# A change to a kernel

A Trainium2 kernel in raw Bass. Each change is traced through the code before it is run; then its result is given, and at the end why.

## The inputs

From the reference program:

~~~python
kernel_name = 'mk_seq_postln_d1_jaxref_r4_d74a36'
~~~

The reference program's inputs, by name, type and shape:

~~~text
L0_attn_x: float32 [4, 2048, 256]
L0_attn_W1q: float32 [256, 256]
L0_attn_b1q: float32 [256]
L0_attn_W2q: float32 [256, 256]
L0_attn_b2q: float32 [256]
L0_attn_W1k: float32 [256, 256]
L0_attn_b1k: float32 [256]
L0_attn_W2k: float32 [256, 256]
L0_attn_b2k: float32 [256]
L0_attn_W1v: float32 [256, 256]
L0_attn_b1v: float32 [256]
L0_attn_W2v: float32 [256, 256]
L0_attn_b2v: float32 [256]
L0_attn_ln_w: float32 [256]
L0_attn_ln_b: float32 [256]
L0_ffn_ln_gamma: float32 [256]
L0_ffn_ln_beta: float32 [256]
L0_ffn_mu: float32 [256, 16, 16]
L0_ffn_scale: float32 [1]
L0_ffn_w1: float32 [16, 256, 64]
L0_ffn_b1: float32 [16, 64]
L0_ffn_w2: float32 [16, 64, 256]
L0_ffn_b2: float32 [16, 256]
~~~

## The kernel

This version passes the check below. Parts that the changes do not touch are left out, as marked.

~~~python
from contextlib import ExitStack
import concourse.bass as bass
from concourse import mybir
F32 = mybir.dt.float32
F32R = mybir.dt.float32r
ALU = mybir.AluOpType
ACT = mybir.ActivationFunctionType
P = 128
GT = 4
LN_EPS = 1e-5
NORM_EPS = 1e-12
BANK = 512
def build(nc, x, xT, W1q, b1q, W2qT_b, W1k, b1k, W2kT_b, W1v, b1v, W2v, b2v, ln_w, ln_b,
          gamma, beta, mu, scale, w1, b1, w2, b2, out):
    B, T, D = x.shape
    _, E, S = mu.shape
    H = w1.shape[2]
    ES = E * S
    KB = D // P
    SB = ES // P
    TILES = B * T // P
    GROUPS = TILES // GT
    GB = GROUPS // B
    TB = TILES // B
# ... lines 25 to 31 left out
    with top:
# ... lines 33 to 36 left out
        bank = [top.enter_context(nc.psum_tensor(f"bank{i}", [P, BANK], F32)) for i in range(8)]
        x1_all = sb("x1_all", [P, TILES, D])
        r2_all = sb("r2_all", [P, TILES])
        ident = sb("ident", [P, P])
# ... lines 41 to 96 left out
        z_ready = sem("z_ready")
        out_ps = bank[6:8]
        def out_tile(c):
            return out_ps[c // 2][:, (c % 2) * D:(c % 2 + 1) * D]
        def out_pair(r):
            return out_ps[r][:, :].rearrange("p (t d) -> p t d", t=2)
        def pair_statistics(dve, a, r):
# ... lines 104 to 106 left out
            nc.vector.tensor_scalar(ve_o[:, 2 * r:2 * r + 2],
                                    st_o[:, r, :].rearrange("p (t s) -> p t s", s=3)[:, :, 2],
                                    1.0 / D, LN_EPS * SCORE_DIV2, ALU.mult, ALU.add).then_inc(o_ve, 1)
        def weight_out(a, c):
            mean = st_o[:, c // 2, 3 * (c % 2) + 1:3 * (c % 2) + 2]
            nc.vector.scalar_tensor_tensor(out=out_tile(c), in0=out_tile(c), scalar=mean, in1=lnw_rows[:, :],
                                           op0=ALU.subtract, op1=ALU.mult).then_inc(o_weighted, 1)
        def add_out(dve, a, c):
# ... lines 115 to 119 left out
            nc.vector.scalar_tensor_tensor(out=z, in0=out_tile(c), scalar=rs_o[:, c:c + 1], in1=z,
                                           op0=ALU.mult, op1=ALU.add).then_inc(z_ready, 1)
        def z_summed(dve, a, r):
            dve.wait_ge(r2_ready, a + 1)
            dve.wait_ge(z_ready, GT * a + 2 * r + 2 + GT)
# ... lines 125 to 127 left out
        def invert_o(pool, a, r):
            pool.wait_ge(o_ve, 2 * a + r + 1)
            pair = slice(2 * r, 2 * r + 2)
            pool.tensor_tensor(rs_o[:, pair], ve_o[:, pair], minus_half[:, pair], ALU.pow).then_inc(o_rs, 1)
        def pair_moments(st):
            return st.rearrange("p r (t s) -> p (r t) s", s=3)
        def z_deviation(dve, a, p):
# ... lines 135 to 137 left out
            nc.vector.tensor_scalar(ve_z[:, p, :], pair_moments(st_z[:, p, :, :])[:, :, 2], 1.0 / D, LN_EPS,
                                    ALU.mult, ALU.add).then_inc(z_ve, 1)
# ... lines 140 to 153 left out
        def invert_x1(pool, a, p):
            pool.wait_ge(z_rs, a + 1)
            pool.tensor_tensor(vinv[:, :], r_z[:, p, :], r_z[:, p, :], ALU.mult).then_inc(z_vinv, 1)
            pool.wait_ge(z_vinv, a + 1)
            pool.tensor_tensor(var_x1[:, :], var_z[:, p, :], vinv[:, :], ALU.mult).then_inc(x1_var, 1)
            pool.wait_ge(x1_var, a + 1)
            pool.tensor_tensor(ve_x1[:, :], var_x1[:, :], eps_cols[:, :], ALU.add).then_inc(x1_ve, 1)
# ... lines 161 to 163 left out
        def scale_tokens(k, q):
            for t in range(GT):
                tile = GT * k + t
                nc.vector.scalar_tensor_tensor(
                    out=xn[q][:, t, 0:D], in0=x1_all[:, bass.ds(tile, 1), :].rearrange("p o d -> p (o d)"),
                    scalar=r2_all[:, bass.ds(tile, 1)], in1=g_rows[:, :],
                    op0=ALU.mult, op1=ALU.mult).then_inc(tok_scaled, 1)
        def add_beta(engine, k, q):
            engine.wait_ge(tok_scaled, GT * k + GT)
            engine.tensor_tensor(xn[q][:, :, 0:D], xn[q][:, :, 0:D],
                               b_rows[:, :].unsqueeze(1).to_broadcast([P, GT, D]), ALU.add).then_inc(xn_ready, 1)
# ... lines 175 to 196 left out
        def round_xnT(act, k, q):
            act.wait_ge(xnT_done, k + 1)
            for kb in range(KB):
                nc.scalar.copy(xnT_hi[q % 2][:, kb, :], xnT_ps[kb][:, :]).then_inc(xnT_rounded, 1)
        def split_xnT(dve, k, q):
            for kb in range(KB):
                dve.wait_ge(xnT_rounded, KB * k + kb + 1)
                nc.vector.tensor_tensor(xnT_lo[q % 2][:, kb, :], xnT_ps[kb][:, :],
                                        xnT_hi[q % 2][:, kb, :].bitcast(F32), ALU.subtract).then_inc(xnT_split, 1)
        with ExitStack() as attn:
            def asb(name, shape, dt=F32):
                return sb(name, shape, dt, attn)
            def asem(name):
                return sem(name, attn)
            KC = D + 2
# ... lines 212 to 218 left out
            v_tok = xn_all[:, 2 * quarter:2 * quarter + GT * D].rearrange("p (t d) -> p t d", t=GT)
            k_tok = xn_all[:, 4 * quarter - GT * KC:4 * quarter].rearrange("p (t d) -> p t d", t=GT)
            w_hi = asb("w_hi", [P, 4, KB, D], F32R)
            w_lo = asb("w_lo", [P, 4, KB, D], F32R)
            m_hi = asb("m_hi", [P, KB, KC], F32R)
# ... lines 224 to 236 stand in the diff
            kT = asb("kT", [P, KB, GTOK])
            hq = asb("hq", [P, KB, GTOK])
            v_hi = asb("v_hi", [P, GT, D], F32R)
            v_lo = asb("v_lo", [P, GT, D], F32R)
            ktok_hi = asb("ktok_hi", [P, GT, D], F32R)
            ktok_lo = asb("ktok_lo", [P, GT, D], F32R)
            masked_hi = asb("masked_hi", [P, GT, P], F32R)
            masked_lo = asb("masked_lo", [P, GT, P], F32R)
            state_hi = asb("state_hi", [P, KB, D], F32R)
            state_lo = asb("state_lo", [P, KB, D], F32R)
            warm = asb("warm", [P, GT])
            mu_in = asb("mu_in", [P, KB, ES])
# ... lines 249 to 254 left out
            ones = asb("ones", [P, P])
# ... lines 256 to 282 left out
            masks_ready = asem("masks_ready")
# ... lines 284 to 296 left out
            b2k_spread = asem("b2k_spread")
            ku_done = asem("ku_done")
# ... lines 299 to 309 stand in the diff
            v_split = asem("v_split")
            kT_done = asem("kT_done")
# ... lines 312 to 320 left out
            state_split = asem("state_split")
            WK1, WQ1, WV1, WV2 = range(4)
# ... lines 323 to 329 stand in the diff
            K_SLOT, V_SLOT = 0, 3
            def q_slot(j):
# ... lines 332 to 334 left out
            tail_hi = [state_hi, h_hi[:, K_SLOT, :, 0:D], h_hi[:, K_SLOT, :, D:2 * D], h_hi[:, V_SLOT, :, 0:D]]
            tail_lo = [state_lo, h_lo[:, K_SLOT, :, 0:D], h_lo[:, K_SLOT, :, D:2 * D], h_lo[:, V_SLOT, :, 0:D]]
# ... lines 337 to 379 left out
                    sp.wait_ge(xb_ready, 2 * g)
                    load_x(g)
# ... lines 382 to 388 stand in the diff
                pool.memset(eps_cols[:, :], LN_EPS)
                pool.memset(warm[:, :], 0.0).then_inc(warm_blank, 1)
                pool.memset(ve_x1[:, :], 0.0).then_inc(ident_blank, 1)
# ... lines 392 to 399 stand in the diff
                        pool.tensor_tensor(xT_lo[:, kb, :], xT_in[:, kb, :], xT_hi[:, kb, :].bitcast(F32),
                                           ALU.subtract).then_inc(x_split, 1)
                def add_ln_b(g):
                    pool.wait_ge(x_loaded, 16 * (g + 1))
                    if isinstance(g, int) and g == 0:
                        pool.wait_ge(rows_loaded, 16 * 3)
                    for r in range(2):
                        xp = x1_all[:, bass.ds(g * GT + 2 * r, 2), :]
                        pool.tensor_tensor(xp, xp, lnb_rows[:, :].unsqueeze(1).to_broadcast([P, 2, D]),
                                           ALU.add).then_inc(xb_ready, 1)
                def split_hv(g, m):
                    pool.wait_ge(h_rounded, 6 * g + 4 + m + 1)
                    pool.tensor_tensor(h_lo[:, V_SLOT, m, :], hv[:, m, :], h_hi[:, V_SLOT, m, :].bitcast(F32),
                                       ALU.subtract).then_inc(hv_split, 1)
                def split_ktok(g, m):
                    pool.wait_ge(ktok_rounded, 2 * g + m + 1)
                    pair = slice(2 * m, 2 * m + 2)
                    pool.tensor_tensor(ktok_lo[:, pair, :], k_tok[:, pair, 0:D], ktok_hi[:, pair, :].bitcast(F32),
                                       ALU.subtract).then_inc(ktok_split, 1)
                def split_v(g, m):
                    pool.wait_ge(v_rounded, 2 * g + m + 1)
# ... lines 421 to 426 stand in the diff
                        invert_norms(pool, 0, 0, minus_half[:, :])
                        add_beta(pool, 1, 1)
                        invert_x1(pool, a - 1, j % 2)
                        return
                    if project:
                        add_ln_b(g)
                        split_hv(g, 0)
# ... lines 434 to 439 stand in the diff
                        else:
                            add_beta(pool, 0, 0)
                        split_ktok(g, 0)
                    if attend:
                        invert_o(pool, a, 1)
# ... lines 445 to 451 stand in the diff
                            invert_x1(pool, a, (j - 1) % 2)
# ... lines 453 to 457 left out
            def _(act):
# ... lines 459 to 464 left out
                def round_x(g):
# ... lines 466 to 469 left out
                    for kb in range(KB):
                        if first:
                            act.wait_ge(first_loaded[kb], 16)
                        nc.scalar.copy(xT_hi[:, kb, :], xT_in[:, kb, :]).then_inc(x_rounded, 1)
                def hidden(g, j, n, m):
                    job = (HK, HQ, HV)[n][m]
                    act.wait_ge(hidden_done, 6 * g + job + 1)
                    ps = job_bank(j, job)[:, :]
                    nc.scalar.activation(h_hi[:, h_slot(j, n), m, :], ps, ACT.Gelu, bias=bias(n, m))
                    exact = (ps, hq[:, m, :], hv[:, m, :])[n]
                    nc.scalar.activation(exact, ps, ACT.Gelu, bias=bias(n, m)).then_inc(h_rounded, 1)
                def round_m():
                    act.wait_ge(m_done, 1)
                    for kb in range(KB):
                        nc.scalar.copy(m_hi[:, kb, :], m_ps[kb][:, 0:KC]).then_inc(m_rounded, 1)
                def round_ktok(g):
# ... lines 486 to 502 stand in the diff
                    nc.scalar.copy(v_hi[:, pair, :], v_tok[:, pair, :]).then_inc(v_rounded, 1)
                def round_masked(g):
                    act.wait_ge(scores_masked, g + 1)
                    nc.scalar.copy(masked_hi[:, :, :], scores_ps[:, :].rearrange("p (c n) -> p c n", c=GT)
                                   ).then_inc(masked_rounded, 1)
                def round_state(ba, i, to=state_hi):
                    act.wait_ge(state_updated, CB * ba + i)
                    nc.scalar.copy(to[:, :, :], state_halves).then_inc(state_rounded, 1)
                def copy_moe_biases():
                    act.wait_ge(moe_turned, 1)
                    nc.scalar.copy(b1T[:, :], scores_ps[:, 0:PAIRS]).then_inc(moe_ready, 1)
                    nc.scalar.copy(b2T[:, :, :], scores_ps[:, E:3 * E].rearrange("p (k e) -> p k e", k=KB)
# ... lines 515 to 518 left out
                def body(g, j, ba, attend=True, project=True, settle=True, more=True):
                    a, ja = g - 1, (j - 1) % GB
                    if not attend:
                        round_x(0)
                        act.wait_ge(bias_turned, 1)
                        nc.scalar.copy(bias_col[:, :], scores_ps[:, 0:3 * KB]).then_inc(bias_ready, 1)
                        act.wait_ge(bias_ready, 1)
                    if not project:
# ... lines 527 to 537 stand in the diff
                        return
                    def follow(c):
# ... lines 540 to 547 stand in the diff
                        round_masked(a)
                    hidden(g, j, WQ1, 0)
                    if not attend:
                        round_m()
# ... lines 552 to 557 stand in the diff
                    hidden(g, j, WV1, 1)
                    if not attend:
                        square_mu()
                    if more:
                        round_x(g + 1)
                    if attend:
                        follow(2)
                        if settle:
                            apply_z(act, a - 1, (ja - 1) % 2, range(GT))
                        follow(3)
                    round_ktok(g)
# ... lines 569 to 577 stand in the diff
                nc.scalar.activation(warm[:, :], warm[:, :], ACT.Gelu).then_inc(table_warm, 1)
                act.wait_ge(table_warm, 1)
# ... lines 580 to 582 left out
            def _(pe):
                def split3(ps, w, xs, start, stop, shared=False):
                    nc.tensor.matmul(ps, w[0], xs[0], start=start, stop=False, skip_group_check=shared)
                    nc.tensor.matmul(ps, w[0], xs[1], start=False, stop=False, skip_group_check=shared)
                    return nc.tensor.matmul(ps, w[1], xs[0], start=False, stop=stop, skip_group_check=shared)
                def first_hidden():
                    ws = [[(w_hi[:, WK1, kb, m * P:(m + 1) * P], w_lo[:, WK1, kb, m * P:(m + 1) * P])
                           for m in range(2)] for kb in range(KB)]
                    ps = [job_bank(0, HK[m])[:, :] for m in range(2)]
# ... lines 592 to 607 left out
                def hidden(g, j, n, m):
# ... lines 609 to 614 left out
                    if not first:
                        if job == 0:
                            pe.wait_ge(v_biased, 2 * g - 1)
# ... lines 618 to 621 left out
                        if job == 3:
                            pe.wait_ge(v_biased, 2 * g)
# ... lines 624 to 628 left out
                    for kb in range(KB):
                        last = split3(job_bank(j, job)[:, :], (w_hi[:, n, kb, cols], w_lo[:, n, kb, cols]),
                                      (xT_hi[:, kb, :], xT_lo[:, kb, :]), kb == 0, kb == KB - 1)
                    last.then_inc(hidden_done, 1)
                def fold_weights():
# ... lines 634 to 639 left out
                    pe.wait_ge(b2k_spread, KB)
                    for kb in range(KB):
# ... lines 642 to 652 stand in the diff
                        pe.wait_ge(m_split, KB)
                    toks = slice(t * P, (t + 1) * P)
                    for kb in range(KB):
                        last = split3(job_bank(j, K2[t])[:, 0:KC], (h_hi[:, K_SLOT, kb, toks], h_lo[:, K_SLOT, kb, toks]),
                                      (m_hi[:, kb, :], m_lo[:, kb, :]), kb == 0, kb == KB - 1)
                    last.then_inc(k_done, 1)
                def project_v(g, j, m):
                    if isinstance(g, int) and g == 0:
# ... lines 661 to 677 left out
                def scores(a, chunks):
                    if chunks[0] == 0:
                        if not (isinstance(a, int) and a == 0):
# ... lines 681 to 683 left out
                    for c in chunks:
                        toks = slice(c * P, (c + 1) * P)
                        for kb in range(KB):
                            last = nc.tensor.matmul(scores_ps[:, toks], kT[:, kb, toks], hq[:, kb, toks],
# ... lines 688 to 701 stand in the diff
                        pe.wait_ge(masked_split, a + 1)
                    if c % 2 == 0:
                        pe.wait_ge(v_split, 2 * a + c // 2 + 1)
                    return split3(out_tile(c), (masked_hi[:, c, :], masked_lo[:, c, :]),
                                  (v_hi[:, c, :], v_lo[:, c, :]), start, stop, shared=True)
                def update_state(a, c, first):
# ... lines 708 to 710 left out
                    for kb in range(KB):
                        for n, (w, r) in enumerate(((ktok_hi, v_hi), (ktok_hi, v_lo), (ktok_lo, v_hi))):
                            last = nc.tensor.matmul(state_halves[:, kb, :], w[:, c, kb * P:(kb + 1) * P], r[:, c, :],
# ... lines 714 to 755 stand in the diff
                    pe.wait_ge(kT_ready, KB * a + 1)
                    turn_xn(pe, 0, 0)
# ... lines 758 to 787 left out
                def sum_mu_squares():
                    pe.wait_ge(mu_squared, 1)
                    pe.wait_ge(ku_ready, 1)
                    for sblk in range(SB):
                        for kb in range(KB):
                            last = nc.tensor.matmul(state_ps[:, sblk:sblk + 1], mu_sq[:, kb, sblk * P:(sblk + 1) * P],
                                                    ones[:, 0:1], start=(kb == 0), stop=(kb == KB - 1))
                    last.then_inc(mu_summed, 1)
                def body(g, j, ba, attend=True, project=True, settle=True, more=True):
                    a, ja = g - 1, (j - 1) % GB
                    p = q_slot(j - 1)
                    opening = attend and not settle
                    if not project:
# ... lines 801 to 807 stand in the diff
                        hidden(g, j, WK1, 0)
                        hidden(g, j, WK1, 1)
# ... lines 810 to 833 left out
                    if attend:
                        chunk(a, ja, ba, 3, p)
# ... lines 836 to 842 left out
                        sum_mu_squares()
                pe.wait_ge(masks_ready, 1)
# ... lines 845 to 850 stand in the diff
                masked = scores_ps[:, :].rearrange("p (c n) -> p c n", c=GT)
                def bias(n, m):
                    return bias_col[:, KB * n + m:KB * n + m + 1]
                def split_weight(n):
# ... lines 855 to 857 left out
                    nc.vector.tensor_tensor(w_lo[:, n, :, :], w_in[:, n, :, :], w_hi[:, n, :, :].bitcast(F32),
                                            ALU.subtract).then_inc(w_split, 1)
                def split_first_x():
                    for kb in range(KB):
                        dve.wait_ge(x_rounded, kb + 1)
                        nc.vector.tensor_tensor(xT_lo[:, kb, :], xT_in[:, kb, :],
                                                xT_hi[:, kb, :].bitcast(F32), ALU.subtract).then_inc(x_split, 1)
                def split_h(g, j, n, m):
# ... lines 866 to 868 left out
                    nc.vector.tensor_tensor(h_lo[:, h_slot(j, n), m, :], exact,
                                            h_hi[:, h_slot(j, n), m, :].bitcast(F32),
                                            ALU.subtract).then_inc(hkq_split, 1)
                def spread_b2k():
                    dve.wait_ge(fold_loaded, 16 * 2)
                    for kb in range(KB):
                        nc.vector.tensor_scalar(b2k_wide[:, kb, :], ones[:, :], w2k_in[:, kb, D:D + 1], None,
                                                ALU.mult).then_inc(b2k_spread, 1)
                def split_m():
                    for kb in range(KB):
                        dve.wait_ge(m_rounded, kb + 1)
                        nc.vector.tensor_tensor(m_lo[:, kb, :], m_ps[kb][:, 0:KC], m_hi[:, kb, :].bitcast(F32),
                                                ALU.subtract).then_inc(m_split, 1)
# ... lines 882 to 884 left out
                def bias_k(g, j, t):
                    dve.wait_ge(k_done, GT * g + t + 1)
                    if isinstance(g, int) and g == 0:
# ... lines 888 to 897 stand in the diff
                    dve.wait_ge(v_done, 2 * g + m + 1)
                    nc.vector.tensor_tensor(v_tok[:, 2 * m:2 * m + 2, :],
# ... lines 900 to 910 stand in the diff
                    dve.wait_ge(masked_rounded, g + 1)
                    nc.vector.tensor_tensor(masked_lo[:, :, :], masked, masked_hi[:, :, :].bitcast(F32),
                                            ALU.subtract).then_inc(masked_split, 1)
                def split_state(ba, i, hi=state_hi, lo=state_lo):
                    dve.wait_ge(state_rounded, CB * ba + i)
                    nc.vector.tensor_tensor(lo[:, :, :], state_halves, hi[:, :, :].bitcast(F32), ALU.subtract
# ... lines 917 to 921 left out
                def mu_factors():
                    nc.vector.tensor_scalar(shift[:, :], scale_col[:, :], -1.0, None, ALU.mult).then_inc(scale_neg, 1)
# ... lines 924 to 926 left out
                    nc.vector.tensor_scalar(mu_fac[:, :], mu_inv[:, :], scale_col[:, :], None,
                                            ALU.mult).then_inc(mu_scaled, 1)
                    dve.wait_ge(mu_scaled, 1)
                    for sblk in range(SB):
                        nc.vector.tensor_scalar(mu_diag[:, sblk, :], ident[:, :], mu_fac[:, sblk:sblk + 1], None,
                                                ALU.mult).then_inc(mu_spread, 1)
                def mu_units():
                    dve.wait_ge(mu_rows, 1)
                    nc.vector.tensor_tensor(mu_unit[:, :, :], mu_in[:, :, :],
                                            state_ps[:, 0:ES].unsqueeze(1).to_broadcast([P, KB, ES]),
                                            ALU.mult).then_inc(mu_united, 1)
# ... lines 938 to 940 left out
                    nc.vector.tensor_tensor(mu_lo[:, :, :], mu_unit[:, :, :], mu_hi[:, :, :].bitcast(F32),
                                            ALU.subtract).then_inc(mu_ready, 1)
                def body(g, j, ba, attend=True, project=True, settle=True, more=True):
                    a, ja = g - 1, (j - 1) % GB
                    p = ja % 2
                    def follow(c):
                        i = GT * ja + c + 1
                        if i < TB:
                            split_state(ba, i)
# ... lines 950 to 955 left out
                    if attend:
# ... lines 957 to 969 stand in the diff
                        pair_statistics(dve, a, 0)
                        follow(1)
# ... lines 972 to 978 left out
                    if attend:
                        follow(2)
# ... lines 981 to 986 left out
                    if attend:
                        follow(3)
# ... lines 989 to 994 left out
                    if attend:
# ... lines 996 to 1002 stand in the diff
                    else:
                        floor_mu()
                def last_body(a, ba):
                    ja, p = (GB - 1), (GB - 1) % 2
                    def tail_state(c):
                        split_state(ba, GT * ja + c, tail_hi[c], tail_lo[c])
# ... lines 1009 to 1016 left out
                    scale_tokens(2, 2)
# ... lines 1018 to 1023 stand in the diff
                split_weight(WV2)
# ... lines 1025 to 1041 left out
        with ExitStack() as moe:
# ... lines 1043 to 1109 left out
            def _(sp):
# ... lines 1111 to 1113 left out
                sp.wait_ge(tile_folded, TILES + TB)
# ... lines 1115 to 1123 left out
            def _(pool):
# ... lines 1125 to 1145 left out
                pool.wait_ge(tile_folded, TILES + TB)
                for w in range(2):
                    pool.memset(hs_blank[w], 0.0).then_inc(hs_blanked, 1)
                def add_residual(k):
                    pool.wait_ge(mix_scaled, k + 1)
                    yk = y[k % GB][:, SUMMED, 0:D]
                    pool.tensor_tensor(yk, yk, x1_all[:, GT * k + SUMMED, :], ALU.add).then_inc(y_added, 1)
# ... lines 1153 to 1160 left out
            def _(act):
                def exps(b, t):
                    q = t // GT % GB
                    act.wait_ge(logits_done, TB * b + t + 1)
                    act.wait_ge(xinv_ready, GB * b + t // GT + 1)
                    nc.scalar.activation(e_tok[:, t % 4, :], log_ps[t % 2][:, 0:ES], ACT.Exp, bias=shift[:, :],
                                         scale=xinv[:, q, t % GT:t % GT + 1],
                                         accum_out=rsum[:, bass.ds(TB * b + t, 1)]).then_inc(e_ready, 1)
# ... lines 1169 to 1223 left out
            def _(pe):
                def logits(b, t):
# ... lines 1226 to 1229 left out
                    pe.wait_ge(e_ready, TB * b + t + 1)
                    ps = log_ps[t % 2][:, 0:ES]
                    for kb in range(KB):
                        hi, lo = xnT_hi[q % 2][:, kb, toks], xnT_lo[q % 2][:, kb, toks]
# ... lines 1234 to 1237 left out
                def fold(b, t):
                    q = t // GT
                    pe.wait_ge(e_ready, TB * b + t + 3)
                    pe.wait_ge(eT_ready, TB * b + t + 1)
                    if t < 2:
                        pe.wait_ge(z_ready, TILES + GT - 2 + 2 * t)
# ... lines 1244 to 1280 left out
                for r in range(PAIRS):
                    ps = bank[2 + r // 4][:, (r % 4) * P:(r % 4 + 1) * P]
# ... lines 1283 to 1289 left out
                for half in range(2):
                    pe.wait_ge(hs_ready, half + 1)
                    for db in range(KB):
                        ps = bank[(4, 0)[db] + half]
# ... lines 1294 to 1320 left out
            def _(dve):
                def copy_eT(b, t):
                    dve.wait_ge(eT_done, TB * b + t + 1)
# ... lines 1324 to 1350 left out
                def normalise_slots(b):
                    dve.wait_ge(tile_folded, TB * b + 2 * TB)
                    for s in range(SB):
                        nc.vector.reciprocal(colinv[:, s:s + 1], fold_ps[s][:, D:D + 1]).then_inc(colinv_ready, 1)
                    for s in range(SB):
                        dve.wait_ge(colinv_ready, SB * b + s + 1)
                        nc.vector.tensor_scalar(slot_in[:, s, :], fold_ps[s][:, 0:D], colinv[:, s:s + 1], None,
                                                ALU.mult).then_inc(slot_in_ready, 1)
# ... lines 1359 to 1381 left out
                for half in range(2):
                    dve.wait_ge(hs_done, half + 1)
                    pairs = slice(half * PAIRS // 2, (half + 1) * PAIRS // 2)
                    for w in range(2):
                        rows = slice(w * H, (w + 1) * H)
                        ps = bank[2 + half][rows, :].rearrange("p (r b e s) -> p r b e s", b=B, e=2, s=S)
                        nc.vector.tensor_tensor(hs_block[w][:, pairs, :, :], ps[:, :, :, w, :],
                                                b1T[rows, pairs].unsqueeze(2).unsqueeze(3).to_broadcast(
                                                    [H, PAIRS // 2, B, S]), ALU.add).then_inc(hs_biased, 1)
# ... lines 1391 to 1462 left out
~~~

## The check

Each version is built for the chip and then run in the instruction-level simulator with its race detector on. The run must end, and the outputs must be finite and agree with the reference within bounds. A version can fail by a data race, a semaphore race, a deadlock, NaN or inf, wrong values, a read of memory that it has not written, or a refusal by the build. The simulator fills memory that was never written with NaN and refuses most reads of bytes that still belong to an earlier tile. The race detector takes semaphore waits and drains, with what follows from them, as order. Queue order serves between TensorE's matmuls and transposes, except in the row-tile case below; on another engine it does not order a compute instruction's write after an earlier compute instruction's read, whatever the distance. It also counts as data races, when nothing orders them, two engines on one PSUM bank and 32-partition quadrant, reads included; two matmuls from different row tiles of one tiling mode into one bank and quadrant; and two Pool instructions in which different Q7 cores both read or both write the same 16 partitions, the cores being counted from each operand's start partition. A wait on an engine's compute instruction covers its earlier compute instructions. Most reads of SBUF or PSUM bytes last written under another tensor's name are refused, padding included.

## Change 1, to the kernel above

~~~diff
--- before.py
+++ after.py
@@ -224,13 +224,15 @@
             m_lo = asb("m_lo", [P, KB, KC], F32R)
             b2k_wide = asb("b2k_wide", [P, KB, P])
             ku_rows = asb("ku_rows", [P, KC])
-            gam_hi = asb("gam_hi", [P, GT], F32R)
-            gam_lo = asb("gam_lo", [P, GT], F32R)
+            v_sum = asb("v_sum", [P, GT, D])
+            vsum_hi = asb("vsum_hi", [P, GT, D], F32R)
+            vsum_lo = asb("vsum_lo", [P, GT, D], F32R)
+            ones_r = asb("ones_r", [P, P], F32R)
             bias_rows = asb("bias_rows", [3 * KB, P])
             bias_col = asb("bias_col", [P, 3 * KB])
             b2v_rows = asb("b2v_rows", [P, D])
             lnb_rows = asb("lnb_rows", [P, D])
-            causal = asb("causal", [P, GT, P])
+            causal = asb("causal", [P, P])
             xT_hi, xT_lo = xnT_hi[0], xnT_lo[0]
             h_hi = asb("h_hi", [P, 4, KB, GTOK], F32R)
             h_lo = asb("h_lo", [P, 4, KB, GTOK], F32R)
@@ -299,11 +301,10 @@
             ku_ready = asem("ku_ready")
             k_done = asem("k_done")
             k_biased = asem("k_biased")
-            gam_rounded = asem("gam_rounded")
-            gam_split = asem("gam_split")
-            out_marked = asem("out_marked")
-            carried = asem("carried")
-            preloaded = asem("preloaded")
+            v_summed = asem("v_summed")
+            vsum_rounded = asem("vsum_rounded")
+            vsum_split = asem("vsum_split")
+            ones_rounded = asem("ones_rounded")
             v_done = asem("v_done")
             v_biased = asem("v_biased")
             v_rounded = asem("v_rounded")
@@ -323,7 +324,6 @@
             HK, HQ, HV, K2, V2, KT = (0, 1), (2, 3), (4, 5), (6, 7, 8, 9), (10, 13), (11, 12)
             JOBS = 14
             CB = TB - 1
-            PB = TB - 2
             scores_ps, state_ps = bank[4], bank[5]
             m_ps, ku_ps = (scores_ps, state_ps), bank[3]
             state_halves = state_ps[:, :].rearrange("p (k d) -> p k d", k=KB)
@@ -382,7 +382,7 @@
             @block.gpsimd
             def _(pool):
                 pool.memset(ident[:, :], 0.0)
-                pool.memset(causal[:, :, :], 1.0)
+                pool.memset(causal[:, :], 1.0)
                 pool.memset(minus_half[:, :], -0.5)
                 pool.memset(ones[:, :], 1.0)
                 pool.memset(n2[:, :, :], 0.0).then_inc(n2_ready, 1)
@@ -392,8 +392,8 @@
                 pool.wait_ge(ident_blank, 1)
                 pool.affine_select(out=ident[:, :], in_=ident[:, :], compare_op=ALU.not_equal, fill=1.0,
                                    base=0, pattern=[[-1, P]], channel_multiplier=1)
-                pool.affine_select(out=causal[:, :, :], in_=causal[:, :, :], compare_op=ALU.is_ge, fill=0.0,
-                                   base=0, pattern=[[0, GT], [1, P]], channel_multiplier=-1).then_inc(masks_ready, 1)
+                pool.affine_select(out=causal[:, :], in_=causal[:, :], compare_op=ALU.is_ge, fill=0.0,
+                                   base=0, pattern=[[1, P]], channel_multiplier=-1).then_inc(masks_ready, 1)
                 def split_x(g):
                     for kb in range(KB):
                         pool.wait_ge(x_rounded, KB * g + kb + 1)
@@ -421,6 +421,11 @@
                     pair = slice(2 * m, 2 * m + 2)
                     pool.tensor_tensor(v_lo[:, pair, :], v_tok[:, pair, :], v_hi[:, pair, :].bitcast(F32),
                                        ALU.subtract).then_inc(v_split, 1)
+                def split_vsum(g, m):
+                    pool.wait_ge(vsum_rounded, 2 * g + m + 1)
+                    pair = slice(2 * m, 2 * m + 2)
+                    pool.tensor_tensor(vsum_lo[:, pair, :], v_sum[:, pair, :], vsum_hi[:, pair, :].bitcast(F32),
+                                       ALU.subtract).then_inc(vsum_split, 1)
                 def body(g, j, ba, attend=True, project=True, settle=True, more=True):
                     a = g - 1
                     if not project:
@@ -434,6 +439,8 @@
                     if attend:
                         invert_o(pool, a, 0)
                     if project:
+                        if attend:
+                            split_vsum(a, 1)
                         split_hv(g, 1)
                         if more:
                             split_x(g + 1)
@@ -445,7 +452,10 @@
                     if project:
                         split_ktok(g, 1)
                         split_v(g, 0)
+                        split_vsum(g, 0)
                         split_v(g, 1)
+                        if not more:
+                            split_vsum(g, 1)
                     if attend and project:
                         invert_z(pool, a, (j - 1) % 2)
                         if more:
@@ -486,17 +496,16 @@
                     if not (isinstance(g, int) and g == 0):
                         act.wait_ge(chunk_done, GT * g)
                     act.wait_ge(k_biased, GT * g + GT)
-                    nc.scalar.copy(gam_hi[:, :], k_tok[:, :, D]).then_inc(gam_rounded, 1)
                     for m in range(2):
                         pair = slice(2 * m, 2 * m + 2)
                         nc.scalar.copy(ktok_hi[:, pair, :], k_tok[:, pair, 0:D]).then_inc(ktok_rounded, 1)
                 def copy_kT(g, j, m):
                     act.wait_ge(kT_done, KB * g + m + 1)
                     nc.scalar.copy(kT[:, m, :], job_bank(j, KT[m])[:, :]).then_inc(kT_ready, 1)
-                def preload(ba, i):
-                    act.wait_ge(carried, CB * ba + i - 1)
-                    act.wait_ge(z_ready, TB * ba + i + 2 - i % 2)
-                    nc.scalar.copy(out_tile(i % GT), out_tile((i - 1) % GT)).then_inc(preloaded, 1)
+                def round_vsum(g, m):
+                    act.wait_ge(v_summed, GT * g + 2 * m + 1)
+                    pair = slice(2 * m, 2 * m + 2)
+                    nc.scalar.copy(vsum_hi[:, pair, :], v_sum[:, pair, :]).then_inc(vsum_rounded, 1)
                 def round_v(g, m):
                     act.wait_ge(v_biased, 2 * g + m + 1)
                     pair = slice(2 * m, 2 * m + 2)
@@ -527,11 +536,9 @@
                         i = GT * ja
                         round_xnT(act, 0, 0)
                         round_state(ba, i + 1, tail_hi[1])
-                        preload(ba, i + 2)
                         nc.scalar.activation(warm[:, :], warm[:, :], ACT.Exp).then_inc(table_warm, 1)
                         round_state(ba, i + 2, tail_hi[2])
                         round_masked(a)
-                        preload(ba, i + 3)
                         apply_z(act, a - 1, (ja - 1) % 2, (0, 1))
                         round_state(ba, i + 3, tail_hi[3])
                         apply_z(act, a - 1, (ja - 1) % 2, (2, 3))
@@ -540,8 +547,6 @@
                         i = GT * ja + c
                         if i + 1 < TB:
                             round_state(ba, i + 1)
-                        if i + 2 < TB:
-                            preload(ba, i + 2)
                     hidden(g, j, WK1, 0)
                     hidden(g, j, WK1, 1)
                     if attend:
@@ -552,6 +557,8 @@
                     hidden(g, j, WQ1, 1)
                     if attend:
                         follow(0)
+                    if attend:
+                        round_vsum(a, 1)
                     hidden(g, j, WV1, 0)
                     if attend:
                         follow(1)
@@ -569,9 +576,12 @@
                     copy_kT(g, j, 0)
                     copy_kT(g, j, 1)
                     round_v(g, 0)
+                    round_vsum(g, 0)
                     if not more:
                         norms(act, 0, 0, range(GT))
                     round_v(g, 1)
+                    if not more:
+                        round_vsum(g, 1)
                     if not attend:
                         copy_moe_biases()
                 act.wait_ge(warm_blank, 1)
@@ -642,11 +652,10 @@
                         last = nc.tensor.matmul(ku_ps[:, 0:KC], b2k_wide[:, kb, :], w2q_in[:, kb, :],
                                                 start=(kb == 0), stop=(kb == KB - 1))
                     last.then_inc(ku_done, 1)
-                def mark_out():
+                def warm_up():
                     for ps in out_ps:
-                        last = nc.tensor.matmul(ps[:, :], ident[:, :], causal[:, :, :].rearrange("p c n -> p (c n)"),
-                                                start=True, stop=True)
-                    last.then_inc(out_marked, 1)
+                        nc.tensor.matmul(ps[:, :], ident[:, :], causal[:, :].unsqueeze(1).to_broadcast([P, GT, P]),
+                                         start=True, stop=True)
                 def project_k(g, j, t):
                     pe.wait_ge(h_rounded, 6 * g + t + 3)
                     if isinstance(g, int) and g == 0:
@@ -688,14 +697,14 @@
                                                     start=(kb == 0), stop=(kb == KB - 1))
                     if chunks[-1] == GT - 1:
                         last.then_inc(scores_done, 1)
-                def read_state(ba, i, c, p, stop, hi=state_hi, lo=state_lo):
+                def read_state(ba, i, c, p, start, stop, hi=state_hi, lo=state_lo):
                     pe.wait_ge(state_split, CB * ba + i)
                     if c == 0:
                         pe.wait_ge(hkq_split, 4 * (GB * ba + i // GT) + 4)
                     toks = slice(c * P, (c + 1) * P)
                     for kb in range(KB):
                         last = split3(out_tile(c), (h_hi[:, p, kb, toks], h_lo[:, p, kb, toks]),
-                                      (hi[:, kb, :], lo[:, kb, :]), False, stop and kb == KB - 1, shared=True)
+                                      (hi[:, kb, :], lo[:, kb, :]), start and kb == 0, stop and kb == KB - 1, shared=True)
                     return last
                 def attend_chunk(a, c, start, stop):
                     if c == 0:
@@ -714,42 +723,42 @@
                                                     start=first and kb == 0 and n == 0, stop=False,
                                                     skip_group_check=True)
                     last.then_inc(state_updated, 1)
-                def carry(a, ba, i):
-                    c = i % GT
-                    if c == 0:
-                        pe.wait_ge(gam_split, a + 1)
-                    if i > 0:
-                        pe.wait_ge(preloaded, PB * ba + i)
-                    split3(out_tile((i + 1) % GT),
-                           (gam_hi[:, c:c + 1].to_broadcast([P, P]), gam_lo[:, c:c + 1].to_broadcast([P, P])),
-                           (v_hi[:, c, :], v_lo[:, c, :]), False, False, shared=True).then_inc(carried, 1)
+                def carry(a, c, start):
+                    if c % 2 == 0:
+                        pe.wait_ge(vsum_split, 2 * a + c // 2 + 1)
+                    if isinstance(a, int) and a == 0 and c == 1:
+                        pe.wait_ge(ones_rounded, 1)
+                    nc.tensor.matmul(out_tile(c), ones_r[:, :], vsum_hi[:, c, :], start=start, stop=False,
+                                     skip_group_check=True)
+                    nc.tensor.matmul(out_tile(c), ones_r[:, :], vsum_lo[:, c, :], start=False, stop=False,
+                                     skip_group_check=True)
                 def chunk(a, ja, ba, c, p):
                     i = GT * ja + c
-                    if 0 < i < TB - 1:
-                        pe.wait_ge(preloaded, PB * ba + i)
+                    if c % 2 == 0:
+                        pe.wait_ge(z_ready, GT * a + c + 2)
                     if i == 0:
-                        pe.wait_ge(z_ready, GT * a + 2)
                         last = attend_chunk(a, c, True, True)
                     elif c == 0:
-                        read_state(ba, i, c, p, False)
+                        read_state(ba, i, c, p, True, False)
+                        carry(a, c, False)
                         last = attend_chunk(a, c, False, True)
                     else:
-                        attend_chunk(a, c, False, False)
-                        last = read_state(ba, i, c, p, True)
+                        attend_chunk(a, c, True, False)
+                        carry(a, c, False)
+                        last = read_state(ba, i, c, p, False, True)
                     last.then_inc(chunk_done, 1)
                     if i < TB - 1:
                         update_state(a, c, i == 0)
-                        carry(a, ba, i)
                 def last_chunks(a, ja, ba, p):
                     i = GT * ja
                     def update(c):
                         pe.wait_ge(state_split, CB * ba + i + c)
                         update_state(a, c, False)
-                        carry(a, ba, i + c)
                     def read(c):
-                        if c < GT - 1:
-                            pe.wait_ge(preloaded, PB * ba + i + c)
-                        read_state(ba, i + c, c, p, False, tail_hi[c], tail_lo[c])
+                        if c % 2 == 0:
+                            pe.wait_ge(z_ready, GT * a + c + 2)
+                        carry(a, c, True)
+                        read_state(ba, i + c, c, p, False, False, tail_hi[c], tail_lo[c])
                     def attend(c):
                         attend_chunk(a, c, False, True).then_inc(chunk_done, 1)
                     pe.wait_ge(v_biased, 2 * a + 1)
@@ -801,7 +810,7 @@
                         last_chunks(a, ja, ba, p)
                         return
                     if not attend:
-                        mark_out()
+                        warm_up()
                         turn_biases()
                         first_hidden()
                     else:
@@ -845,6 +854,7 @@
                 run_groups(body, pe, lambda: None)
             @block.vector
             def _(dve):
+                nc.vector.memset(v_sum[:, 0, :], 0.0)
                 nc.vector.memset(rs_o[:, :], 0.0).then_inc(z_ready, GT)
                 nc.vector.memset(nm_z[:, :, :], 0.0).then_inc(x1_ready, 2 * GT)
                 nc.vector.memset(r_z[:, :, :], 0.0).then_inc(r2_ready, 2)
@@ -888,10 +898,6 @@
                         dve.wait_ge(ku_ready, 1)
                     nc.vector.tensor_tensor(k_tok[:, t, :], job_bank(j, K2[t])[:, 0:KC], ku_rows[:, :], ALU.add
                                             ).then_inc(k_biased, 1)
-                def split_gamma(g):
-                    dve.wait_ge(gam_rounded, g + 1)
-                    nc.vector.tensor_tensor(gam_lo[:, :], k_tok[:, :, D], gam_hi[:, :].bitcast(F32), ALU.subtract
-                                            ).then_inc(gam_split, 1)
                 def bias_v(g, j, m):
                     if isinstance(g, int) and g == 0:
                         dve.wait_ge(rows_loaded, 16 * 3)
@@ -900,11 +906,32 @@
                                             job_bank(j, V2[m])[:, :].rearrange("p (t d) -> p t d", t=2),
                                             b2v_rows[:, :].unsqueeze(1).to_broadcast([P, 2, D]),
                                             ALU.add).then_inc(v_biased, 1)
+                def sum_v(g, j, c):
+                    dve.wait_ge(v_biased, 2 * g + c // 2 + 1)
+                    if not (isinstance(g, int) and g == 0):
+                        dve.wait_ge(v_summed, GT * g + c)
+                        dve.wait_ge(vsum_split, 2 * g)
+                    elif c > 0:
+                        dve.wait_ge(v_summed, c)
+                    gamma = k_tok[:, c, D:D + 1]
+                    if j == 0 and c == 0:
+                        last = nc.vector.tensor_scalar(v_sum[:, 1, :], v_tok[:, 0, :], gamma, None, ALU.mult)
+                    else:
+                        last = nc.vector.scalar_tensor_tensor(out=v_sum[:, c + 1, :], in0=v_tok[:, c, :], scalar=gamma,
+                                                              in1=v_sum[:, c, :], op0=ALU.mult, op1=ALU.add)
+                    last.then_inc(v_summed, 2 if j == GB - 1 and c == GT - 2 else 1)
+                def close_sum(g, j):
+                    if j < GB - 1:
+                        dve.wait_ge(v_summed, GT * g + GT - 1)
+                        dve.wait_ge(vsum_split, 2 * g + 1)
+                        nc.vector.scalar_tensor_tensor(out=v_sum[:, 0, :], in0=v_tok[:, GT - 1, :],
+                                                       scalar=k_tok[:, GT - 1, D:D + 1], in1=v_sum[:, GT - 1, :],
+                                                       op0=ALU.mult, op1=ALU.add).then_inc(v_summed, 1)
                 def mask_scores(a):
                     dve.wait_ge(scores_done, a + 1)
                     for c in range(GT):
                         last = nc.vector.scalar_tensor_tensor(out=masked[:, c, :], in0=masked[:, c, :],
-                                                              scalar=k_tok[:, c, D:D + 1], in1=causal[:, c, :],
+                                                              scalar=k_tok[:, c, D:D + 1], in1=causal[:, :],
                                                               op0=ALU.add, op1=ALU.mult)
                     last.then_inc(scores_masked, 1)
                 def split_masked(g):
@@ -957,13 +984,18 @@
                         split_masked(a)
                     if attend and not settle:
                         mu_units()
+                    if attend:
+                        sum_v(a, ja, 1)
                     split_h(g, j, WQ1, 0)
                     if not attend:
                         split_m()
+                    else:
+                        sum_v(a, ja, 2)
                     if not more:
                         scale_tokens(0, 0)
                     split_h(g, j, WQ1, 1)
                     if attend:
+                        close_sum(a, ja)
                         follow(0)
                         if settle:
                             shift_z(dve, a - 1, 1 - p)
@@ -996,7 +1028,10 @@
                         add_out(dve, a, 2)
                         add_out(dve, a, 3)
                         z_summed(dve, a, 1)
-                    split_gamma(g)
+                    sum_v(g, j, 0)
+                    if not more:
+                        sum_v(g, j, 1)
+                        sum_v(g, j, 2)
                     if attend:
                         z_statistics(a, p, 1)
                         z_deviation(dve, a, p)
@@ -1018,6 +1053,7 @@
                 split_weight(WK1)
                 split_first_x()
                 dve.wait_ge(masks_ready, 1)
+                nc.vector.tensor_copy(ones_r[:, :], ones[:, :]).then_inc(ones_rounded, 1)
                 spread_b2k()
                 split_weight(WQ1)
                 split_weight(WV1)
~~~

### Trace

**Step 1. Hunks in order.**
- Allocations: `gam_hi/gam_lo` go; `v_sum`, `vsum_hi`, `vsum_lo` `[P, GT, D]` and `ones_r` come; `causal` shrinks to `[P, P]`.
- Semaphores: the gamma, mark, carry and preload ones go; `v_summed`, `vsum_rounded`, `vsum_split`, `ones_rounded` come. `PB` goes.
- Pool: one-tile causal mask; `split_vsum(a, 1)`, `(g, 0)`, and at the end `(g, 1)`.
- ACT: gamma copy and `preload` go; `round_vsum` comes at three places.
- PE: `warm_up` replaces `mark_out`; `read_state` takes `start`; `carry` adds `ones_r` times `vsum` to `out_tile(c)`; `chunk` and `read` wait on `z_ready`.
- DVE: memset of `v_sum[:, 0, :]`, `sum_v`, `close_sum`, the `ones_r` copy; `split_gamma` goes.

**Step 2. Is the arithmetic the same?** Previously gamma times v was contracted over partitions on PE. Now slot c holds the running sum of `k_tok[:, c', D] * v_tok[:, c', :]` over earlier chunks, and `ones_r` sums the partitions. At j=0, c=0, slot 1 = v0·γ0 without slot 0. c=1 fills slot 2 and c=2 fills slot 3. `close_sum` puts slot 3 + v3·γ3 in slot 0. Chunk i=0 takes no carry, so stale slot 0 at a batch start is rounded but never multiplied. Slot 0 on the first trip is the memset zero, not NaN. The values agree; hi plus lo against exact ones keeps the precision.

**Step 3. `v_summed` values.** Group 0 (j=0, more groups in the batch): c=0 gives 1, c=1 gives 2, c=2 gives 3, `close_sum` gives 4. A last group of a batch gives 4g+1, 4g+2, then +2 to 4g+4. Waits: `round_vsum(g,0)` at 4g+1, `round_vsum(g,1)` at 4g+3, the next `sum_v` at 4(g+1). All are reached, by one engine, in order. For a=0 as an int, the `elif c > 0` branch waits 1 and 2, which covers the accumulation's read-after-write.

**Step 4. Can `v_sum` be overwritten while read?** `sum_v(g, ·)` waits `vsum_split, 2 * g`, hence both pairs of g-1 were rounded by ACT and split by Pool. `close_sum` writes slot 0 after `vsum_split, 2 * g + 1`, the split of pair 0. DVE's own older reads of slot c+1 are covered by `v_summed` at 4g or above. Closed on both sides.

**Step 5. `vsum_hi/lo` against PE reads.** `round_vsum(g, 0)` follows `round_ktok(g)`, which waits `chunk_done, GT * g`; `carry` of chunks 0 to 3 of g-1 precedes those increments. `round_vsum(a, 1)` runs in body g after the previous body's `chunk_done, GT * a`. Pool's write follows `vsum_rounded`. PE reads after `vsum_split` 2a+1 for c 0 and 1, 2a+2 for c 2 and 3. These orders hold.

**Step 6. Inputs of the sums.** `k_tok[:, c, D]` is DVE-written by `bias_k`; `sum_v` waits `v_biased`. The K2 jobs (6 to 9) come before V2 (10, 13), so that wait covers them if `bias_k` is issued first; those calls are left out. Does the next `bias_k` or `bias_v` overwrite what `close_sum(a)` still reads? `close_sum` precedes `follow(0)`, whose `state_split` is awaited by `read_state` of chunk 1. A later PE increment to `k_done` then carries the order, given chunk 1 ahead of `project_k`; the PE body lines are left out.

**Step 7. Deadlock through Pool?** Chunk 2 needs `vsum_split` 2a+2. Pool gets there after `split_hv(g,0)` and `invert_o(a,0)`, which need the first hidden V job and chunk 1. ACT's `round_vsum(a,1)` needs 4a+3 from `sum_v(a,2)`, issued ahead of `follow(0)` on DVE. DVE's only new wait on the way is 2a+1, met in the previous body. In the final body, `sum_v(g,j,1)` and `(2)` follow `sum_v(g,j,0)`, ACT rounds after `round_v(g,1)`, and Pool splits last. No cycle appears.

**Step 8. PSUM output banks.** `z_ready` starts at 4 and gains 1 per `add_out`. Chunk 0 of a waits 4a+2: `add_out(a-1,1)` has finished with bank 6. Chunk 2 waits 4a+4: `add_out(a-1,3)` has finished with bank 7. In the `attn` block ACT no longer touches these banks. Chunk 1 opens with `start=True` in chunk 0's bank, clearing bits there, but chunk 0 is already complete in `chunk`, and the data stay (the Trainium skill, PSUM: `first_mm` clears bits, not data). Within a chunk, only the first matmul starts and the later ones accumulate.

**Step 9. The same question in `last_chunks`.** `read(c)` now begins with `carry(a, c, True)`, and `attend(c)` adds later with start False. If `read(1)` were issued between `read(0)` and `attend(0)`, bank 6's bits for tile 0 would be cleared and `attend(0)` would overwrite its partial sum. The Trainium skill's PSUM page warns of exactly that. The call order is left out. ACT's tail order (two state rounds, `round_masked`, the third) does not fix where the reads stand. This stays open.

**Step 10. Operands and setup.** `ones_r` is written after `masks_ready`, which covers Pool's memset of `ones`; PE waits `ones_rounded` at a=0, c=1, the first `carry`. `warm_up` streams a 512-column broadcast of `causal` over two fp32 banks, behind PE's `masks_ready` wait. The pointer scalar `gamma` is fp32 SBUF `[P,1]`, legal. `mask_scores` takes `causal[:, :]` of shape `[P, P]`, matching `masked[:, c, :]`. With D of 256, growth is about 11 KiB per partition; the total cannot be formed.

**Step 11. Aliases.** `v_tok` lies in the third quarter of `xn_all`. `scale_tokens(0,0)` writes the first, so it misses it. `scale_tokens(2,2)` comes in `last_body`, after the deviation statistics issued behind the sums; its immediate waits are left out.

**Step 12. Weighing.** The counters, slots and bank reuse agree throughout the printed lines. The forecast is a pass. The riskiest new access is the start-flagged matmul into a shared bank: for `chunk` it is closed by the sequential order and `pe.wait_ge(z_ready, GT * a + c + 2)`; for the tail, where it is `carry`, only hidden order decides, and wrong values would be the failure there.

Verdict before the run: it passes the check (chance of passing: 62 in 100).

### Result

The version failed with a data race.

~~~text
RaceCondition: Single-core race (core 0)
READ(vsum_lo) without proper synchronization with prior op WRITE(vsum_lo) which is Pool instruction #97, but this READ is only synchronized with Pool instructions through #96.
Prior Instruction I-405 :  PL TensorTensor wait:S[vsum_rounded]>=R[Pool_tmp_315] out=[dt.float32r@vsum_lo_set:[[1024, 128], [1, 512]]] in=[dt.float32@v_sum_set:[[1024, 128], [1, 512]], dt.float32@vsum_hi_set:[[1024, 128], [1, 512]]] op=AluOpType.subtract  update:S[vsum_split]++1
Current Instruction I-2474 :  PE Matmult out=[dt.float32@bank6_set+256:[[512, 128], [1, 256]]] in=[dt.float32r@vsum_lo_set+256:[[1024, 128], [1, 256]], dt.float32r@ones_r_set:[[128, 128], [1, 128]]] start_tensor_calc=False stop_tensor_calc=False tile_size=(128, 128) tile_position=(0, 0) 
~~~

## Trying a fix

The message pairs PE's read of `vsum_lo+256`, slot 1, into `bank6+256`, chunk 1's tile, with Pool instruction #97, `split_vsum(g, 0)`'s write of slots 0 and 1; PE is ordered only through #96, which fits `split_v(g, 0)`, issued just before it. `carry` waits on `vsum_split` only under `if c % 2 == 0:`. At a batch's start `chunk` takes `if i == 0:` and calls no `carry`, so `carry(a, 1, False)` comes first and waits for nothing from that split. Step 5 took the wait as given. The repair must order every `carry`, chunk 1 included, after its own pair's split, which an unconditional wait inside `carry` does. Step 9's open hazard, the second start flag in one bank in `read`, is mended too: the even tile's start already clears both tiles' bits.

~~~diff
--- before.py
+++ after.py
@@ -725,6 +725,5 @@
                     last.then_inc(state_updated, 1)
                 def carry(a, c, start):
-                    if c % 2 == 0:
-                        pe.wait_ge(vsum_split, 2 * a + c // 2 + 1)
+                    pe.wait_ge(vsum_split, 2 * a + c // 2 + 1)
                     if isinstance(a, int) and a == 0 and c == 1:
                         pe.wait_ge(ones_rounded, 1)
@@ -758,5 +757,5 @@
                         if c % 2 == 0:
                             pe.wait_ge(z_ready, GT * a + c + 2)
-                        carry(a, c, True)
+                        carry(a, c, c % 2 == 0)
                         read_state(ba, i + c, c, p, False, False, tail_hi[c], tail_lo[c])
                     def attend(c):
~~~

Chunk 1 now waits for `vsum_split` at 2a+1, reached in the preceding body, so no cycle arises; chunk 3 repeats a wait already met. In the tail, an odd tile's first matmul finds its bits cleared by the even tile's start and overwrites, whether or not `attend` of the even tile came between, provided the even read comes first, which is likely. Remaining risks are left-out lines: the SBUF total, and `bias_k` overwriting gamma still being read. Chance of passing: 82 in 100.

The patched version passed the check.

The pass confirms that an unconditional `vsum_split` wait in `carry` cures the race and builds no deadlock; the patched version was not run on a chip. Chunks 2 and 3 gain no order. The flag `c % 2 == 0` was not run alone: "is mended too" is unproven, since no run showed a fault there, and it guesses at the left-out call order in `last_chunks`.

## Why change 1 failed

The detector's rule decides the case: a PE read must follow Pool's write through semaphore waits, and one wait can serve two chunks only if it runs before both. Before the change it did: `carry` was called after `update_state` in every chunk with `i < TB - 1`, the first of a batch included, so `gam_split` was waited at each c=0. A chip is exposed too: the Trainium skill's architecture page says that engines run in parallel and that unsynchronised access is a real hazard.

The trace in hindsight. Step 5 is false: "PE reads after `vsum_split` 2a+1 for c 0 and 1". It assumed that a `carry` at c=0 runs first in each group. Step 2 had already written "Chunk i=0 takes no carry", and step 10 calls c=1 "the first `carry`". The write in the message waits on a register value, so it likely belongs to the first group of a later batch and not to group 0, where an int `g` gives a fixed count.

Step 7's phrase "DVE's only new wait on the way is 2a+1" is also false, though harmless: past group 0, `sum_v(a, 1)` and `sum_v(a, 2)` wait for `vsum_split` at 2a as well, and they wait on `v_biased` and `v_summed`. None of these waits closes a cycle.

Step 12's forecast of a pass falls with step 5. The `z_ready` wait that it cites does order the reuse of the bank, but it orders nothing on `vsum_lo`.

Step 9's suspicion, a start flag on c=1 clearing tile 0's bits in the tail, was left open because the call order is unprinted. The patched version passes `c % 2 == 0`, so c=1 and c=3 clear nothing. Whether the old flag would have given wrong values was not run.

To carry over. When one wait at an even index is meant to cover the odd index too, follow the branch that skips the even call, here the first chunk of a batch, and list the waits that have really run before the first read.
